# A change to a kernel

A Trainium2 kernel in raw Bass. Each change is traced through the code before it is run; then its result is given, and at the end why.

## The inputs

From the reference program:

~~~python
kernel_name = 'mk_cond_resid_d1_seqx_r2_3a38c0'
_drawn_inputs = setup_inputs
def setup_inputs(seed: int=0):
    np.random.seed(seed)
    _w = jnp.asarray
    def _rec_inputs():
        import jax
        import jax.numpy as jnp
        _rk = jax.random.key(seed)
        x = -0.0003929 + 0.9999 * jax.random.normal(jax.random.fold_in(_rk, 1), (8, 1024, 512), jnp.float32)
        _lenS = 1024 - jax.random.randint(jax.random.fold_in(_rk, 7), (8,), 0, max(1, 1024 // 4) + 1, jnp.int32)
        _lenS2 = 1024 - jax.random.randint(jax.random.fold_in(_rk, 8), (8,), 0, max(1, 1024 // 4) + 1, jnp.int32)
        itok_BxS_2_50255 = jax.random.randint(jax.random.fold_in(_rk, 11), (8, 1024), 2, 25128, jnp.int32)
        cond_1024 = -0.00920427 + 1.00102 * jax.random.normal(jax.random.fold_in(_rk, 12), (8, 512), jnp.float32)
        return (x, itok_BxS_2_50255, cond_1024)
    x, itok_BxS_2_50255, cond_1024 = _rec_inputs()
    def _L0_cond_setup():
        import jax, jax.numpy as jnp
        import numpy as np
        HASH_PRIME = 5099
        MIN_CAPACITY = 4
        key = jax.random.key(seed)
        ks = jax.random.split(key, 8)
        B, T, D, F, E = (8, 1024, 512, 1024, 16)
        return {'x': jax.random.normal(ks[0], (B, T, D), dtype=jnp.float32), 'token_ids': jax.random.randint(ks[1], (B, T), 0, 50257, dtype=jnp.int32), 'shift_state': jax.random.normal(ks[2], (B, D), dtype=jnp.float32), 'time_maa_k': jax.random.uniform(ks[3], (D,), dtype=jnp.float32), 'time_maa_r': jax.random.uniform(ks[4], (D,), dtype=jnp.float32), 'w_recept': jax.random.normal(ks[5], (D, D), dtype=jnp.float32) * 0.02, 'w_key': jax.random.normal(ks[6], (E, D, F), dtype=jnp.float32) * 0.02, 'w_value': jax.random.normal(ks[7], (E, F, D), dtype=jnp.float32) * 0.02}
    _L0_cond_all = _L0_cond_setup()
    _L0_cond_in = {k: v for k, v in _L0_cond_all.items() if k in ('time_maa_k', 'time_maa_r', 'w_recept', 'w_key', 'w_value')}
    del _L0_cond_all
    return {'x': x, 'itok_BxS_2_50255': itok_BxS_2_50255, 'cond_1024': cond_1024, 'L0_cond_time_maa_k': _L0_cond_in['time_maa_k'], 'L0_cond_time_maa_r': _L0_cond_in['time_maa_r'], 'L0_cond_w_recept': _L0_cond_in['w_recept'], 'L0_cond_w_key': _L0_cond_in['w_key'], 'L0_cond_w_value': _L0_cond_in['w_value']}
def setup_inputs(seed=0):
    import zlib
    import numpy as np
    out = dict(_drawn_inputs(seed))
    spreads = {}
    factors = {'cond_1024': 8.0, 'L0_cond_time_maa_r': 8.0, 'L0_cond_w_recept': 6.101}
    for name, (base, spread) in spreads.items():
        noise = np.random.default_rng([zlib.crc32(name.encode()), seed]).standard_normal(out[name].shape)
        drawn = base * np.exp(spread * noise) if base else spread * noise
        out[name] = jnp.asarray(drawn.astype(out[name].dtype))
    for name, factor in factors.items():
        out[name] = (out[name] * factor).astype(out[name].dtype)
    return out
~~~

## The kernel

This version passes the check below. Parts that the changes do not touch are left out, as marked.

~~~python
from contextlib import ExitStack
import concourse.bass as bass
from concourse import mybir
F32 = mybir.dt.float32
F32R = mybir.dt.float32r
BF16 = mybir.dt.bfloat16
I32 = mybir.dt.int32
ALU = mybir.AluOpType
ACT = mybir.ActivationFunctionType
AX_X = mybir.AxisListType.X
HASH_PRIME = 5099
P = 128
RAW_SLOTS = 3
H_SLOTS = 3
MIX_SLOTS = 3
def moe_token_shift(nc, xs, ids, maa_k, maa_r, w_recept, w_key, w_value, out):
    B, T = ids.shape
    E, D, F = w_key.shape
    N = B * T
    C = N // E
    J = N // P
    ST = C // P
# ... lines 23 to 32 stand in the diff
        def psum(name):
# ... lines 34 to 40 stand in the diff
        row_cur = sb("row_cur", [P, A], I32)
        row_prev = sb("row_prev", [P, A], I32)
        row_out = sb("row_out", [P, A], I32)
# ... lines 44 to 55 stand in the diff
        xk_lo = sb("xk_lo", [P, KD, C], F32R)
        xr_hi = sb("xr_hi", [P, KD, C], F32R)
        xr_lo = sb("xr_lo", [P, KD, C], F32R)
        hid = sb("hid", [P, H_SLOTS, C], F32)
# ... lines 60 to 127 stand in the diff
        s_raw = [sem(f"s_raw{i}") for i in range(RAW_SLOTS)]
        s_cur = [[sem(f"s_cur{b}{t}") for t in range(ST)] for b in range(2)]
# ... lines 130 to 141 stand in the diff
        s_whi = sem("s_whi")
        s_wlo = sem("s_wlo")
        s_dx = sem("s_dx")
        s_T = sem("s_T")
        s_xT = sem("s_xT")
        s_mix = sem("s_mix")
        s_xhi = sem("s_xhi")
        s_xlo = sem("s_xlo")
        s_R = sem("s_R")
        s_gate = sem("s_gate")
        s_U = sem("s_U")
        s_relu = sem("s_relu")
        s_sq = sem("s_sq")
        s_hhi = sem("s_hhi")
        s_hlo = sem("s_hlo")
        s_D = sem("s_D")
        s_y = sem("s_y")
        s_res = sem("s_res")
        wr_raw = raw[:, 0:2, :].rearrange("p s (h d) -> p (s h) d", d=D)
        block = ctx.enter_context(nc.Block())
        @block.sync
        def _(sp):
            sp.dma_start(id_i, ids.rearrange("b (q j) -> (b q) j", j=J)).then_inc(s_ids, 16)
# ... lines 165 to 170 left out
            value = w_value.rearrange("e (c i p) d -> e c p i d", p=P, i=FPC)
            for n in range(E * NCH):
                e, c = divmod(n, NCH)
                if n < 2:
                    sp.wait_ge(s_wrT, KD)
                if n >= RAW_SLOTS:
                    sp.wait_ge(s_wlo, n - RAW_SLOTS + 1)
                slot = raw[:, n % RAW_SLOTS, :]
                if c < KD:
                    sp.dma_start(slot, key[e, c]).then_inc(s_raw[n % RAW_SLOTS], 16)
                else:
                    sp.dma_start(slot.rearrange("p (i d) -> p i d", i=FPC),
# ... lines 183 to 242 stand in the diff
        def weight_dst(n, key, value):
            c = n % NCH
            return key[:, c, :] if c < KD else value[:, (c - KD) * FPC:(c - KD + 1) * FPC, :].rearrange(
                "p i d -> p (i d)")
        @block.scalar
        def _(act):
# ... lines 249 to 259 stand in the diff
                act.copy(xT[:, n % 2, :], tx[n % 2][:, :]).then_inc(s_xT, 1)
            def split_mix(e, k):
                for i, hi in enumerate((xr_hi, xk_hi)):
                    v = (e * KD + k) * 2 + i
                    act.wait_ge(s_mix, v + 1)
                    act.copy(hi[:, k, :], mix[:, v % MIX_SLOTS, :]).then_inc(s_xhi, 1)
            def relu(n):
                act.wait_ge(s_U, n + 1)
                if n >= H_SLOTS:
                    act.wait_ge(s_hlo, n - H_SLOTS + 1)
                act.activation(hid[:, n % H_SLOTS, :], acc[n % 4][:, :], ACT.Relu).then_inc(s_relu, 1)
            def split_hidden(n):
                act.wait_ge(s_sq, n + 1)
                act.copy(h_hi[:, n % KF, :], hid[:, n % H_SLOTS, :]).then_inc(s_hhi, 1)
            def sigmoid(e, t):
                act.wait_ge(s_R, e * ST + t + 1)
# ... lines 276 to 301 stand in the diff
                    relu(n)
                    if m > 0:
                        split_hidden(n - 1)
                    if m < NCH - KD:
# ... lines 306 to 382 stand in the diff
                                  wr_hi[:, k, :].bitcast(F32), ALU.subtract).then_inc(s_wrlo, 1)
            def split_weight(n):
# ... lines 385 to 390 stand in the diff
                dve.tensor_tensor(dxrow[:, t, :], dxrow[:, t, :], xrow[:, e % 2, t, :],
                                  ALU.subtract).then_inc(s_dx, 1)
            def mix_sum(e, k, i):
                n = e * KD + k
                v = 2 * n + i
                if i == 0:
                    dve.wait_ge(s_xT, n + 1)
                if v >= MIX_SLOTS:
                    dve.wait_ge(s_xlo, v - MIX_SLOTS + 1)
                dve.scalar_tensor_tensor(mix[:, v % MIX_SLOTS, :], td[n % 2][:, :],
                                         (maar, maak)[i][:, k:k + 1], xT[:, n % 2, :],
                                         ALU.mult, ALU.add).then_inc(s_mix, 1)
            def split_mix(e, k, i):
                v = (e * KD + k) * 2 + i
                dve.wait_ge(s_xhi, v + 1)
                dve.tensor_tensor((xr_lo, xk_lo)[i][:, k, :], mix[:, v % MIX_SLOTS, :],
                                  (xr_hi, xk_hi)[i][:, k, :].bitcast(F32), ALU.subtract).then_inc(s_xlo, 1)
            def square(n):
                dve.wait_ge(s_relu, n + 1)
                h = hid[:, n % H_SLOTS, :]
                dve.tensor_tensor(h, h, h, ALU.mult).then_inc(s_sq, 1)
            def split_hidden(n):
                dve.wait_ge(s_hhi, n + 1)
                dve.tensor_tensor(h_lo[:, n % KF, :], hid[:, n % H_SLOTS, :],
                                  h_hi[:, n % KF, :].bitcast(F32), ALU.subtract).then_inc(s_hlo, 1)
            def result(e, t):
                n = e * ST + t
                dve.wait_ge(s_D, n + 1)
                dve.scalar_tensor_tensor(gate[:, t, :], acc[t][:, :], mask[:, n:n + 1], gate[:, t, :],
                                         ALU.mult, ALU.mult).then_inc(s_y, 1)
# ... lines 421 to 448 stand in the diff
                    square(n)
                    if m > 0:
# ... lines 451 to 476 stand in the diff
                for k in range(KD):
                    bank = (tx[0], td[0], tx[1], td[1])[k]
                    for r in range(KD):
# ... lines 480 to 498 stand in the diff
                pe.matmul(bank[:, :], hi, m_lo, start=False, stop=False)
                return pe.matmul(bank[:, :], lo, m_hi, start=False, stop=last)
            def receptance(e, t):
                if e > 0:
                    pe.wait_ge(s_y, (e - 1) * ST + t + 1)
                for k in range(KD):
                    if t == 0:
                        pe.wait_ge(s_xlo, (e * KD + k) * 2 + 1)
                    rows = slice(t * P, (t + 1) * P)
                    mm = triple(acc[t], xr_hi[:, k, rows], xr_lo[:, k, rows], wr_hi[:, k, :], wr_lo[:, k, :],
                                k == 0, k == KD - 1)
                mm.then_inc(s_R, 1)
            def up(e, m):
                n = e * KF + m
                if m < ST:
                    pe.wait_ge(s_gate, e * ST + m + 1)
                else:
                    pe.wait_ge(s_relu, n - 3)
                cols = slice(m * P, (m + 1) * P)
                for k in range(KD):
                    if m == 0:
                        pe.wait_ge(s_wlo, e * NCH + k + 1)
                        pe.wait_ge(s_xlo, (e * KD + k) * 2 + 2)
# ... lines 522 to 528 stand in the diff
                    if t == 0:
                        if k % FPC == 0:
                            pe.wait_ge(s_wlo, e * NCH + KD + k // FPC + 1)
# ... lines 532 to 550 stand in the diff
            for t in range(ST):
                receptance(0, t)
# ... lines 553 to 569 stand in the diff
    from concourse import mybir as _mybir
    from concourse.bass_utils import run_bass_kernel_spmd as _run
    x = _np.asarray(inputs["x"])
    cond = _np.asarray(inputs["cond_1024"])
    B, T, D = x.shape
    arrays = {
        "xs": _np.concatenate([cond[:, None, :], x], axis=1).reshape(B * (T + 1), D),
        "token_ids": _np.ascontiguousarray(inputs["itok_BxS_2_50255"]),
        "time_maa_k": _np.ascontiguousarray(inputs["L0_cond_time_maa_k"]),
        "time_maa_r": _np.ascontiguousarray(inputs["L0_cond_time_maa_r"]),
        "w_recept": _np.ascontiguousarray(inputs["L0_cond_w_recept"]),
        "w_key": _np.ascontiguousarray(inputs["L0_cond_w_key"]),
# ... lines 582 to 584 left out
    args = [nc.dram_tensor(name, a.shape, _mybir.dt.from_np(a.dtype), kind="ExternalInput").ap()
            for name, a in arrays.items()]
    out = nc.dram_tensor("out", (B * T, D), _mybir.dt.float32, kind="ExternalOutput").ap()
    moe_token_shift(nc, *args, out)
    r = _run(nc, [arrays], core_ids=[0])
    return r.results[0]["out"].reshape(B, T, D)
~~~

## The check

Each version is built for the chip and then run in the instruction-level simulator with its race detector on. The run must end, and the outputs must be finite and agree with the reference within bounds. A version can fail by a data race, a semaphore race, a deadlock, NaN or inf, wrong values, a read of memory that it has not written, or a refusal by the build. The simulator fills memory that was never written with NaN and refuses most reads of bytes that still belong to an earlier tile. The race detector takes semaphore waits and drains, with what follows from them, as order. Queue order serves between TensorE's matmuls and transposes, except in the row-tile case below; on another engine it does not order a compute instruction's write after an earlier compute instruction's read, whatever the distance. It also counts as data races, when nothing orders them, two engines on one PSUM bank and 32-partition quadrant, reads included; two matmuls from different row tiles of one tiling mode into one bank and quadrant; and two Pool instructions in which different Q7 cores both read or both write the same 16 partitions, the cores being counted from each operand's start partition. A wait on an engine's compute instruction covers its earlier compute instructions. Most reads of SBUF or PSUM bytes last written under another tensor's name are refused, padding included.

## Change 1, to the kernel above

~~~diff
--- before.py
+++ after.py
@@ -23,10 +23,13 @@
     A = N // P
     KD, KF = D // P, F // P
     assert E & (E - 1) == 0 and E * C == N and T & (T - 1) == 0 and T % J == 0
-    assert D == 512 and F % P == 0 and ST == KD == 4 and KF == 8
+    assert D == 512 and F == 2 * D and ST == KD == 4 and KF == 8
+    unhash = pow(HASH_PRIME, -1, E)
     CHUNK = F
     FPC = CHUNK // D
     NCH = KD + KF // FPC
+    N_CONST = 7
+    ROUTE_TOTALS, ROUTE_DROPS = 7, 22
     with ExitStack() as ctx:
         def sb(name, shape, dt):
             return ctx.enter_context(nc.sbuf_tensor(name, shape, dt))
@@ -34,7 +37,7 @@
             return ctx.enter_context(nc.psum_tensor(name, [P, 512], F32))
         def sem(name):
             return ctx.enter_context(nc.semaphore(name))
-        ident = sb("ident", [P, P], F32)
+        ident = sb("ident", [P, P], F32R)
         maak = sb("maak", [P, KD], F32)
         maar = sb("maar", [P, KD], F32)
         mask = sb("mask", [P, A], F32)
@@ -44,12 +47,54 @@
         wr_hi = sb("wr_hi", [P, KD, D], F32R)
         wr_lo = sb("wr_lo", [P, KD, D], F32R)
         raw = sb("raw", [P, RAW_SLOTS, CHUNK], F32)
+        xrow = sb("xrow", [P, 2, ST, D], F32)
+        dxrow = sb("dxrow", [P, ST, D], F32)
+        with ExitStack() as routing:
+            def rt(name, shape, dt=F32):
+                return routing.enter_context(nc.sbuf_tensor(name, shape, dt))
+            identf = rt("identf", [P, P])
+            residue = rt("residue", [P, E, J], I32)
+            residue_b = rt("residue_b", [P, E, J], BF16)
+            segment = rt("segment", [P, E, J], BF16)
+            onehot = rt("onehot", [P, E, J], BF16)
+            cum = rt("cum", [P, E, J])
+            prod = rt("prod", [P, E, J])
+            tri = rt("tri", [P, P], BF16)
+            ones = rt("ones", [P, P], BF16)
+            totals = rt("totals", [P, E], BF16)
+            drop_total = rt("drop_total", [P, 1], BF16)
+            index_b = rt("index_b", [P, P, J], BF16)
+            index_j = rt("index_j", [P, J], BF16)
+            oh_b = rt("oh_b", [P, P, J], BF16)
+            oh_a = rt("oh_a", [P, A, J], BF16)
+            oh_aw = rt("oh_aw", [P, 2, A, J], BF16)
+            b_b = rt("b_b", [P, J], BF16)
+            a_b = rt("a_b", [P, J], BF16)
+            wide = {name: rt(name, [P, J], dt) for name, dt in (
+                ("id_i", I32), ("id_low", I32), ("id_low_b", BF16), ("e_i", I32), ("e_f", F32),
+                ("slot_keep", F32), ("within", F32), ("keep", F32), ("drop", F32), ("drop_cum", F32),
+                ("drop_rank", F32), ("slot_drop", F32), ("slot_diff", F32), ("slot_i", I32),
+                ("b_i", I32), ("a_i", I32), ("ones_j", F32))}
+            slot_base = rt("slot_base", [P, E])
+            off = rt("off", [P, E])
+            filled = rt("filled", [P, E])
+            empty = rt("empty", [P, E])
+            empty_incl = rt("empty_incl", [P, E])
+            empty_excl = rt("empty_excl", [P, E])
+            lane = rt("lane", [P, 1])
+            slot_pos = rt("slot_pos", [P, ST])
+            tok_j = rt("tok_j", [P, A])
+            tok_f = rt("tok_f", [P, A])
+            tok_i = rt("tok_i", [P, A], I32)
+            batch_i = rt("batch_i", [P, A], I32)
+            batch_f = rt("batch_f", [P, A])
+        id_i = wide["id_i"][:, :]
         wk_hi = sb("wk_hi", [P, KD, F], F32R)
         wk_lo = sb("wk_lo", [P, KD, F], F32R)
         wv_hi = sb("wv_hi", [P, KF, D], F32R)
         wv_lo = sb("wv_lo", [P, KF, D], F32R)
-        xrow = sb("xrow", [P, 2, ST, D], F32)
-        dxrow = sb("dxrow", [P, ST, D], F32)
+        rows_hi = wk_hi[:, :, :].rearrange("p t (i d) -> p t i d", i=2)
+        rows_lo = wk_lo[:, :, :].rearrange("p t (i d) -> p t i d", i=2)
         xT = sb("xT", [P, 2, C], F32)
         mix = sb("mix", [P, MIX_SLOTS, C], F32)
         xk_hi = sb("xk_hi", [P, KD, C], F32R)
@@ -60,68 +105,12 @@
         h_hi = sb("h_hi", [P, KF, C], F32R)
         h_lo = sb("h_lo", [P, KF, C], F32R)
         gate = sb("gate", [P, ST, D], F32)
-        xflat = xrow[:, :, :, :].rearrange("p a t d -> p (a t d)")
-        onehot = xflat[:, 0:E * J].rearrange("p (e j) -> p e j", e=E)
-        cum = xflat[:, E * J:2 * E * J].rearrange("p (e j) -> p e j", e=E)
-        prod = xflat[:, 2 * E * J:3 * E * J].rearrange("p (e j) -> p e j", e=E)
-        keepmask = xflat[:, 3 * E * J:4 * E * J].rearrange("p (e j) -> p e j", e=E)
-        small = gate[:, :, :].rearrange("p t d -> p (t d)")
-        cursor = [0]
-        def scratch(n, dt=F32):
-            at = cursor[0]
-            cursor[0] += n
-            v = small[:, at:at + n]
-            return v if dt == F32 else v.bitcast(dt)
-        id_i = scratch(J, I32)
-        e_i = scratch(J, I32)
-        e_f = scratch(J)
-        slot_keep = scratch(J)
-        within = scratch(J)
-        keep = scratch(J)
-        drop = scratch(J)
-        drop_cum = scratch(J)
-        drop_rank = scratch(J)
-        slot_drop = scratch(J)
-        slot_diff = scratch(J)
-        slot_f = scratch(J)
-        slot_i = scratch(J, I32)
-        b_i = scratch(J, I32)
-        a_i = scratch(J, I32)
-        b_f = scratch(J)
-        a_f = scratch(J)
-        iota_e = scratch(E)
-        slot_base = scratch(E)
-        off = scratch(E)
-        filled = scratch(E)
-        empty = scratch(E)
-        empty_incl = scratch(E)
-        empty_excl = scratch(E)
-        ones_j = scratch(J)
-        lane = scratch(1)
-        slot_pos = scratch(ST)
-        tok_j = scratch(A)
-        tok_f = scratch(A)
-        tok_i = scratch(A, I32)
-        batch_i = scratch(A, I32)
-        batch_f = scratch(A)
-        assert cursor[0] <= ST * D
-        bfs = dxrow[:, :, :].rearrange("p t d -> p (t d)").bitcast(BF16)
-        tri = bfs[:, 512:512 + P]
-        ones = bfs[:, 640:640 + P]
-        totals = bfs[:, 768:768 + E]
-        drop_total = bfs[:, 784:786]
-        iota_row = bfs[:, 800:800 + P]
-        OHS = 8
-        oh_b = mix[:, :, :].rearrange("p s c -> p (s c)").bitcast(BF16)[:, 0:OHS * P].rearrange(
-            "p (s b) -> p s b", s=OHS)
-        oh_a = hid[:, :, :].rearrange("p s c -> p (s c)").bitcast(BF16)[:, 0:OHS * 2 * A].rearrange(
-            "p (s h a) -> p s h a", s=OHS, h=2)
         acc = [psum(f"acc{i}") for i in range(4)]
         tx = [psum(f"tx{i}") for i in range(2)]
         td = [psum(f"td{i}") for i in range(2)]
         count_ps = acc[0]
         drop_ps = acc[1]
-        inv_ps = acc[2]
+        inv_ps = (acc[2], acc[3])
         s_ids = sem("s_ids")
         s_maa = sem("s_maa")
         s_wrec = [sem(f"s_wrec{k}") for k in range(KD)]
@@ -130,12 +119,17 @@
         s_prev = [sem(f"s_prev{t}") for t in range(ST)]
         s_scat = [[sem(f"s_scat{b}{t}") for t in range(ST)] for b in range(2)]
         s_zero = sem("s_zero")
+        s_table = sem("s_table")
         s_const = sem("s_const")
+        s_index = sem("s_index")
         s_route = sem("s_route")
         s_count = sem("s_count")
         s_oh = sem("s_oh")
         s_inv = sem("s_inv")
         s_rows = sem("s_rows")
+        s_ident = sem("s_ident")
+        s_rhi = sem("s_rhi")
+        s_rlo = sem("s_rlo")
         s_wrT = sem("s_wrT")
         s_wrhi = sem("s_wrhi")
         s_wrlo = sem("s_wrlo")
@@ -183,60 +177,70 @@
                                  value[e, c - KD]).then_inc(s_raw[n % RAW_SLOTS], 16)
         @block.gpsimd
         def _(pool):
-            pool.memset(ident[:, :], 0.0).then_inc(s_zero, 1)
-            pool.memset(tri, 1.0).then_inc(s_zero, 1)
-            pool.memset(ones, 1.0).then_inc(s_const, 1)
-            pool.memset(ones_j, 1.0).then_inc(s_const, 1)
-            pool.memset(keepmask, 1.0).then_inc(s_zero, 1)
-            pool.iota(iota_e, [[1, E]], base=0, channel_multiplier=0,
-                      allow_small_or_imprecise_dtypes=True).then_inc(s_const, 1)
-            pool.iota(slot_base, [[C, E]], base=-1, channel_multiplier=0,
-                      allow_small_or_imprecise_dtypes=True).then_inc(s_const, 1)
-            pool.iota(iota_row, [[1, P]], base=0, channel_multiplier=0,
-                      allow_small_or_imprecise_dtypes=True).then_inc(s_const, 1)
-            pool.iota(lane, [[0, 1]], base=0, channel_multiplier=1,
-                      allow_small_or_imprecise_dtypes=True).then_inc(s_const, 1)
-            pool.iota(slot_pos, [[P, ST]], base=0, channel_multiplier=1,
-                      allow_small_or_imprecise_dtypes=True).then_inc(s_const, 1)
+            small_ints = {"allow_small_or_imprecise_dtypes": True}
+            pool.iota(residue[:, :, :], [[unhash, E], [0, J]], base=0,
+                      channel_multiplier=0).then_inc(s_table, 1)
+            pool.memset(segment[:, :, :], 1.0).then_inc(s_zero, 1)
+            pool.wait_ge(s_zero, 1)
+            pool.memset(segment[:, :, 0:1], 0.0).then_inc(s_table, 1)
+            pool.memset(tri[:, :], 1.0).then_inc(s_zero, 1)
+            pool.memset(ones[:, :], 1.0).then_inc(s_const, 1)
+            pool.memset(identf[:, :], 0.0).then_inc(s_zero, 1)
+            pool.wait_ge(s_zero, 2)
+            pool.affine_select(out=tri[:, :], in_=tri[:, :], compare_op=ALU.is_gt, fill=0.0,
+                               base=0, pattern=[[1, P]], channel_multiplier=-1).then_inc(s_const, 1)
+            pool.iota(slot_base[:, :], [[C, E]], base=-1, channel_multiplier=0,
+                      **small_ints).then_inc(s_const, 1)
+            pool.memset(wide["ones_j"][:, :], 1.0).then_inc(s_const, 1)
+            pool.iota(lane[:, :], [[0, 1]], base=0, channel_multiplier=1,
+                      **small_ints).then_inc(s_const, 1)
+            pool.iota(slot_pos[:, :], [[P, ST]], base=0, channel_multiplier=1,
+                      **small_ints).then_inc(s_const, 1)
             pool.wait_ge(s_zero, 3)
-            pool.affine_select(out=ident[:, :], in_=ident[:, :], compare_op=ALU.not_equal, fill=1.0,
+            pool.affine_select(out=identf[:, :], in_=identf[:, :], compare_op=ALU.not_equal, fill=1.0,
                                base=0, pattern=[[-1, P]], channel_multiplier=1).then_inc(s_const, 1)
-            pool.affine_select(out=tri, in_=tri, compare_op=ALU.is_gt, fill=0.0,
-                               base=0, pattern=[[1, P]], channel_multiplier=-1).then_inc(s_const, 1)
-            pool.memset(keepmask[:, :, 0:1], 0.0).then_inc(s_const, 1)
+            pool.iota(index_j[:, :], [[1, J]], base=0, channel_multiplier=0,
+                      **small_ints).then_inc(s_index, 1)
+            pool.iota(index_b[:, :, :], [[1, P], [0, J]], base=0, channel_multiplier=0,
+                      **small_ints).then_inc(s_index, 1)
             def gather(e, t, rows, dst, s):
                 a = e * ST + t
                 pool.indirect_dma_start(dst, None, xs,
                                         bass.IndirectOffsetOnAxis(rows[:, a:a + 1], 0)).then_inc(s, 16)
-            def gather_prev(e):
+            def gather_prev(e, t):
                 if e > 0:
-                    pool.wait_ge(s_T, KD * e)
-                for t in range(ST):
-                    gather(e, t, row_prev, dxrow[:, t, :], s_prev[t])
-            def gather_cur(e):
-                for t in range(ST):
-                    if e >= 2:
-                        pool.wait_ge(s_scat[e % 2][t], 16 * (e // 2))
-                    gather(e, t, row_cur, xrow[:, e % 2, t, :], s_cur[e % 2][t])
+                    pool.wait_ge(s_rlo, 2 * (ST * (e - 1) + t + 1))
+                gather(e, t, row_prev, dxrow[:, t, :], s_prev[t])
+            def gather_cur(e, t):
+                if e >= 2:
+                    pool.wait_ge(s_scat[e % 2][t], 16 * (e // 2))
+                gather(e, t, row_cur, xrow[:, e % 2, t, :], s_cur[e % 2][t])
             def scatter(e, t):
                 a = e * ST + t
                 pool.wait_ge(s_res, e * ST + t + 1)
                 pool.indirect_dma_start(out, bass.IndirectOffsetOnAxis(row_out[:, a:a + 1], 0),
                                         xrow[:, e % 2, t, :], None).then_inc(s_scat[e % 2][t], 16)
             pool.wait_ge(s_rows, 1)
-            gather_prev(0)
-            gather_cur(0)
-            gather_cur(1)
-            gather_prev(1)
+            for t in range(ST):
+                gather_cur(0, t)
+                gather_prev(0, t)
+            pool.wait_ge(s_rows, 2)
+            for t in range(ST):
+                gather_cur(1, t)
+            for t in range(ST):
+                gather_prev(1, t)
             for e in range(E):
+                more = e + 2 < E
                 scatter(e, 0)
                 scatter(e, 1)
-                if e + 2 < E:
-                    gather_prev(e + 2)
                 scatter(e, 2)
+                if more:
+                    for t in range(ST):
+                        gather_prev(e + 2, t)
                 scatter(e, 3)
-                if e + 2 < E:
-                    gather_cur(e + 2)
+                if more:
+                    for t in range(ST):
+                        gather_cur(e + 2, t)
             for b in range(2):
                 for t in range(ST):
                     pool.wait_ge(s_scat[b][t], 16 * (E // 2))
@@ -249,11 +253,18 @@
             def split_weight(n):
                 e, c = divmod(n, NCH)
                 act.wait_ge(s_raw[n % RAW_SLOTS], 16 * (n // RAW_SLOTS + 1))
-                if e > 0 and c == 0:
-                    act.wait_ge(s_U, KF * e)
+                if c == 0:
+                    act.wait_ge(s_T, KD * (e + 1))
                 if e > 0 and c == KD:
                     act.wait_ge(s_D, ST * e)
                 act.copy(weight_dst(n, wk_hi, wv_hi), raw[:, n % RAW_SLOTS, :]).then_inc(s_whi, 1)
+            def split_rows(e):
+                if e > 0:
+                    act.wait_ge(s_U, KF * e)
+                for t in range(ST):
+                    act.wait_ge(s_dx, e * ST + t + 1)
+                    act.copy(rows_hi[:, t, 0, :], xrow[:, e % 2, t, :]).then_inc(s_rhi, 1)
+                    act.copy(rows_hi[:, t, 1, :], dxrow[:, t, :]).then_inc(s_rhi, 1)
             def copy_xT(e, k):
                 n = e * KD + k
                 act.wait_ge(s_T, n + 1)
@@ -276,26 +287,21 @@
                 if e > 0:
                     act.wait_ge(s_res, (e - 1) * ST + t + 1)
                 act.activation(gate[:, t, :], acc[t][:, :], ACT.Sigmoid).then_inc(s_gate, 1)
+            act.wait_ge(s_const, N_CONST)
+            act.copy(ident[:, :], identf[:, :]).then_inc(s_ident, 1)
             for k in range(KD):
                 act.wait_ge(s_wrT, k + 1)
                 act.copy(wr_hi[:, k, :], (tx[0], td[0], tx[1], td[1])[k][:, :]).then_inc(s_wrhi, 1)
-            for c in range(RAW_SLOTS):
-                split_weight(c)
-            def mixes(e, weights):
-                copy_xT(e, 0)
-                copy_xT(e, 1)
-                split_mix(e, 0)
-                split_mix(e, 1)
-                for k in (2, 3):
-                    if weights:
-                        split_weight(weights.pop(0))
+            def mixes(e):
+                split_rows(e)
+                for k in range(KD):
                     copy_xT(e, k)
                     split_mix(e, k)
-                for n in weights:
-                    split_weight(n)
+                for c in range(KD):
+                    split_weight(e * NCH + c)
                 for t in range(ST):
                     sigmoid(e, t)
-            mixes(0, [RAW_SLOTS])
+            mixes(0)
             for e in range(E):
                 for m in range(KF):
                     n = e * KF + m
@@ -306,77 +312,104 @@
                         split_weight(e * NCH + KD + m)
                 split_hidden(n)
                 if e + 1 < E:
-                    mixes(e + 1, [(e + 1) * NCH + c for c in range(KD)])
+                    mixes(e + 1)
         @block.vector
         def _(dve):
             steps = [0]
-            def step(ins):
+            v = {name: t[:, :] for name, t in wide.items()}
+            def step(ins, read_next=True):
                 steps[0] += 1
                 ins.then_inc(s_route, 1)
-                dve.wait_ge(s_route, steps[0])
-            def over_j(v):
-                return v.unsqueeze(2).to_broadcast([P, E, J])
-            def over_e(v):
-                return v.unsqueeze(1).to_broadcast([P, E, J])
+                if read_next:
+                    dve.wait_ge(s_route, steps[0])
+            def over_j(w):
+                return w[:, :].unsqueeze(2).to_broadcast([P, w.shape[1], J])
+            def over(w, n):
+                return w.unsqueeze(1).to_broadcast([P, n, J])
+            dve.wait_ge(s_table, 2)
+            step(dve.tensor_scalar(residue[:, :, :], residue[:, :, :], E - 1, None, ALU.bitwise_and))
+            step(dve.tensor_copy(residue_b[:, :, :], residue[:, :, :]), False)
             dve.wait_ge(s_ids, 16)
-            step(dve.tensor_scalar(e_i, id_i, E - 1, None, ALU.bitwise_and))
-            step(dve.tensor_scalar(e_i, e_i, HASH_PRIME % E, None, ALU.mult))
-            step(dve.tensor_scalar(e_i, e_i, E - 1, None, ALU.bitwise_and))
-            step(dve.tensor_copy(e_f, e_i))
-            dve.wait_ge(s_const, 10)
-            step(dve.tensor_tensor(onehot, over_e(e_f), over_j(iota_e), ALU.is_equal))
-            step(dve.tensor_tensor_scan(cum.rearrange("p e j -> p (e j)"),
-                                        keepmask.rearrange("p e j -> p (e j)"),
-                                        onehot.rearrange("p e j -> p (e j)"), 0.0, ALU.mult, ALU.add))
-            step(dve.tensor_copy(totals, cum[:, :, J - 1]))
+            step(dve.tensor_scalar(v["id_low"], v["id_i"], E - 1, None, ALU.bitwise_and))
+            step(dve.tensor_copy(v["id_low_b"], v["id_low"]))
+            step(dve.tensor_tensor(onehot[:, :, :], over(v["id_low_b"], E), residue_b[:, :, :],
+                                   ALU.is_equal))
+            step(dve.tensor_tensor_scan(cum[:, :, :].rearrange("p e j -> p (e j)"),
+                                        segment[:, :, :].rearrange("p e j -> p (e j)"),
+                                        onehot[:, :, :].rearrange("p e j -> p (e j)"), 0.0,
+                                        ALU.mult, ALU.add))
+            step(dve.tensor_copy(totals[:, :], cum[:, :, J - 1]), False)
+            assert steps[0] == ROUTE_TOTALS
+            step(dve.tensor_scalar(v["e_i"], v["id_low"], HASH_PRIME % E, None, ALU.mult))
+            step(dve.tensor_scalar(v["e_i"], v["e_i"], E - 1, None, ALU.bitwise_and))
+            step(dve.tensor_copy(v["e_f"], v["e_i"]), False)
+            dve.wait_ge(s_const, N_CONST)
             dve.wait_ge(s_count, 1)
-            step(dve.tensor_tensor(off, count_ps[:, 0:E], slot_base, ALU.add))
-            step(dve.tensor_tensor(cum, cum, over_j(off), ALU.add))
-            step(dve.tensor_tensor(prod, cum, onehot, ALU.mult))
-            step(dve.tensor_reduce(slot_keep, prod.rearrange("p e j -> p j e"), AX_X, ALU.add))
-            step(dve.scalar_tensor_tensor(within, e_f, -float(C), slot_keep, ALU.mult, ALU.add))
-            step(dve.tensor_scalar(keep, within, float(C), None, ALU.is_lt))
-            step(dve.tensor_scalar(drop, within, float(C), None, ALU.is_ge))
-            step(dve.tensor_tensor_scan(drop_cum, ones_j, drop, 0.0, ALU.mult, ALU.add))
-            step(dve.tensor_copy(drop_total[:, 0:1], drop_cum[:, J - 1:J]))
-            step(dve.tensor_scalar(filled, count_ps[:, E:2 * E], float(C), None, ALU.min))
-            step(dve.tensor_scalar(empty, filled, -1.0, float(C), ALU.mult, ALU.add))
-            step(dve.tensor_tensor_scan(empty_incl, ones_j[:, 0:E], empty, 0.0, ALU.mult, ALU.add))
-            step(dve.tensor_tensor(empty_excl, empty_incl, empty, ALU.subtract))
+            step(dve.tensor_tensor(off[:, :], count_ps[:, 0:E], slot_base[:, :], ALU.add), False)
+            step(dve.tensor_scalar(filled[:, :], count_ps[:, E:2 * E], float(C), None, ALU.min))
+            step(dve.tensor_tensor(cum[:, :, :], cum[:, :, :], over_j(off), ALU.add), False)
+            step(dve.tensor_scalar(empty[:, :], filled[:, :], -1.0, float(C), ALU.mult, ALU.add))
+            step(dve.tensor_tensor(prod[:, :, :], cum[:, :, :], onehot[:, :, :], ALU.mult), False)
+            step(dve.tensor_tensor_scan(empty_incl[:, :], v["ones_j"][:, 0:E], empty[:, :], 0.0,
+                                        ALU.mult, ALU.add))
+            step(dve.tensor_reduce(v["slot_keep"], prod[:, :, :].rearrange("p e j -> p j e"), AX_X,
+                                   ALU.add), False)
+            step(dve.tensor_tensor(empty_excl[:, :], empty_incl[:, :], empty[:, :], ALU.subtract))
+            step(dve.scalar_tensor_tensor(v["within"], v["e_f"], -float(C), v["slot_keep"],
+                                          ALU.mult, ALU.add))
+            step(dve.tensor_scalar(v["drop"], v["within"], float(C), None, ALU.is_ge))
+            step(dve.tensor_tensor_scan(v["drop_cum"], v["ones_j"], v["drop"], 0.0, ALU.mult, ALU.add))
+            step(dve.tensor_copy(drop_total[:, :], v["drop_cum"][:, J - 1:J]), False)
+            assert steps[0] == ROUTE_DROPS
+            step(dve.tensor_scalar(v["keep"], v["within"], float(C), None, ALU.is_lt), False)
             dve.wait_ge(s_count, 2)
-            step(dve.tensor_scalar(drop_rank, drop_cum, drop_ps[:, 0:1], -1.0, ALU.add, ALU.add))
-            step(dve.tensor_tensor(prod, over_e(drop_rank), over_j(empty_excl), ALU.is_ge))
-            step(dve.tensor_tensor(prod, prod, over_j(filled), ALU.mult))
-            step(dve.tensor_reduce(slot_drop, prod.rearrange("p e j -> p j e"), AX_X, ALU.add))
-            step(dve.tensor_tensor(slot_drop, slot_drop, drop_rank, ALU.add))
-            step(dve.tensor_tensor(slot_diff, slot_keep, slot_drop, ALU.subtract))
-            step(dve.tensor_tensor(slot_diff, slot_diff, keep, ALU.mult))
-            step(dve.tensor_tensor(slot_f, slot_diff, slot_drop, ALU.add))
-            step(dve.tensor_copy(slot_i, slot_f))
-            step(dve.tensor_scalar(b_i, slot_i, P - 1, None, ALU.bitwise_and))
-            step(dve.tensor_scalar(a_i, slot_i, P.bit_length() - 1, None, ALU.logical_shift_right))
-            step(dve.tensor_copy(b_f, b_i))
-            step(dve.tensor_copy(a_f, a_i))
-            for j in range(J):
-                if j >= OHS:
-                    dve.wait_ge(s_inv, j - OHS + 1)
-                dve.tensor_scalar(oh_b[:, j % OHS, :], iota_row, b_f[:, j:j + 1], None, ALU.is_equal)
-                dve.tensor_scalar(oh_a[:, j % OHS, 0, :], iota_row[:, 0:A], a_f[:, j:j + 1], lane,
-                                  ALU.is_equal, ALU.mult)
-                dve.tensor_scalar(oh_a[:, j % OHS, 1, :], iota_row[:, 0:A], a_f[:, j:j + 1], float(j),
-                                  ALU.is_equal, ALU.mult).then_inc(s_oh, 1)
-            dve.wait_ge(s_inv, J)
-            step(dve.tensor_copy(tok_j, inv_ps[:, A:2 * A]))
-            step(dve.scalar_tensor_tensor(tok_f, inv_ps[:, 0:A], float(J), tok_j, ALU.mult, ALU.add))
-            step(dve.tensor_copy(tok_i, tok_f))
-            step(dve.tensor_scalar(batch_i, tok_i, T.bit_length() - 1, None, ALU.logical_shift_right))
-            step(dve.tensor_copy(batch_f, batch_i))
-            step(dve.tensor_copy(row_out[:, :], tok_i))
-            step(dve.tensor_tensor(row_prev[:, :], tok_f, batch_f, ALU.add))
-            step(dve.scalar_tensor_tensor(row_cur[:, :], tok_f, 1.0, batch_f, ALU.add, ALU.add))
-            dve.tensor_tensor(mask[:, :].rearrange("p (e t) -> p e t", t=ST),
-                              slot_pos.unsqueeze(1).to_broadcast([P, E, ST]),
-                              filled.unsqueeze(2).to_broadcast([P, E, ST]), ALU.is_lt).then_inc(s_rows, 1)
+            step(dve.tensor_scalar(v["drop_rank"], v["drop_cum"], drop_ps[:, 0:1], -1.0,
+                                   ALU.add, ALU.add))
+            step(dve.tensor_tensor(prod[:, :, :], over(v["drop_rank"], E), over_j(empty_excl),
+                                   ALU.is_ge))
+            step(dve.tensor_tensor(prod[:, :, :], prod[:, :, :], over_j(filled), ALU.mult))
+            step(dve.tensor_reduce(v["slot_drop"], prod[:, :, :].rearrange("p e j -> p j e"), AX_X,
+                                   ALU.add))
+            step(dve.tensor_tensor(v["slot_drop"], v["slot_drop"], v["drop_rank"], ALU.add))
+            step(dve.tensor_tensor(v["slot_diff"], v["slot_keep"], v["slot_drop"], ALU.subtract))
+            step(dve.tensor_tensor(v["slot_diff"], v["slot_diff"], v["keep"], ALU.mult))
+            step(dve.tensor_tensor(v["slot_i"], v["slot_diff"], v["slot_drop"], ALU.add))
+            step(dve.tensor_scalar(v["a_i"], v["slot_i"], P.bit_length() - 1, None,
+                                   ALU.logical_shift_right), False)
+            step(dve.tensor_scalar(v["b_i"], v["slot_i"], P - 1, None, ALU.bitwise_and))
+            step(dve.tensor_copy(a_b[:, :], v["a_i"]), False)
+            step(dve.tensor_copy(b_b[:, :], v["b_i"]))
+            dve.wait_ge(s_index, 2)
+            def weigh_a(a0, a1):
+                step(dve.tensor_tensor(oh_a[:, a0:a1, :], over(a_b[:, :], a1 - a0), index_b[:, a0:a1, :],
+                                       ALU.is_equal))
+                step(dve.tensor_scalar(oh_aw[:, 0, a0:a1, :], oh_a[:, a0:a1, :], lane[:, 0:1], None,
+                                       ALU.mult), False)
+                dve.tensor_tensor(oh_aw[:, 1, a0:a1, :], oh_a[:, a0:a1, :],
+                                  over(index_j[:, :], a1 - a0), ALU.mult).then_inc(s_oh, 1)
+            def row_numbers(a0, a1, inv):
+                n = a1 - a0
+                f, i, bi, bf = (w[:, a0:a1] for w in (tok_f, tok_i, batch_i, batch_f))
+                step(dve.tensor_copy(tok_j[:, a0:a1], inv[:, n:2 * n]))
+                step(dve.scalar_tensor_tensor(f, inv[:, 0:n], float(J), tok_j[:, a0:a1],
+                                              ALU.mult, ALU.add))
+                step(dve.tensor_copy(i, f))
+                step(dve.tensor_scalar(bi, i, T.bit_length() - 1, None, ALU.logical_shift_right))
+                step(dve.tensor_copy(bf, bi))
+                step(dve.scalar_tensor_tensor(row_cur[:, a0:a1], f, 1.0, bf, ALU.add, ALU.add), False)
+                step(dve.tensor_tensor(row_prev[:, a0:a1], f, bf, ALU.add), False)
+                dve.tensor_copy(row_out[:, a0:a1], i).then_inc(s_rows, 1)
+            step(dve.tensor_tensor(oh_b[:, :, :], over(b_b[:, :], P), index_b[:, :, :], ALU.is_equal),
+                 False)
+            weigh_a(0, ST)
+            step(dve.tensor_tensor(mask[:, :].rearrange("p (e t) -> p e t", t=ST),
+                                   slot_pos[:, :].unsqueeze(1).to_broadcast([P, E, ST]),
+                                   filled[:, :].unsqueeze(2).to_broadcast([P, E, ST]), ALU.is_lt), False)
+            dve.wait_ge(s_inv, 1)
+            row_numbers(0, ST, inv_ps[0])
+            weigh_a(ST, A)
+            dve.wait_ge(s_inv, 2)
+            row_numbers(ST, A, inv_ps[1])
             for k in range(KD):
                 dve.wait_ge(s_wrhi, k + 1)
                 dve.tensor_tensor(wr_lo[:, k, :], (tx[0], td[0], tx[1], td[1])[k][:, :],
@@ -385,6 +418,12 @@
                 dve.wait_ge(s_whi, n + 1)
                 dve.tensor_tensor(weight_dst(n, wk_lo, wv_lo), raw[:, n % RAW_SLOTS, :],
                                   weight_dst(n, wk_hi, wv_hi).bitcast(F32), ALU.subtract).then_inc(s_wlo, 1)
+            def split_rows(e):
+                for t in range(ST):
+                    for i, row in enumerate((xrow[:, e % 2, t, :], dxrow[:, t, :])):
+                        dve.wait_ge(s_rhi, 2 * (e * ST + t) + i + 1)
+                        dve.tensor_tensor(rows_lo[:, t, i, :], row, rows_hi[:, t, i, :].bitcast(F32),
+                                          ALU.subtract).then_inc(s_rlo, 1)
             def diff(e, t):
                 dve.wait_ge(s_prev[t], 16 * (e + 1))
                 dve.wait_ge(s_cur[e % 2][t], 16 * (e // 2 + 1))
@@ -421,28 +460,20 @@
                 dve.wait_ge(s_y, n + 1)
                 dve.tensor_tensor(xrow[:, e % 2, t, :], gate[:, t, :], xrow[:, e % 2, t, :],
                                   ALU.add).then_inc(s_res, 1)
-            def mixes(e, between):
-                mix_sum(e, 0, 0)
-                mix_sum(e, 0, 1)
-                mix_sum(e, 1, 0)
-                split_mix(e, 0, 0)
-                mix_sum(e, 1, 1)
-                split_mix(e, 0, 1)
-                split_mix(e, 1, 0)
-                split_mix(e, 1, 1)
-                between[0]()
-                for k in (2, 3):
-                    mix_sum(e, k, 0)
-                    mix_sum(e, k, 1)
-                    split_mix(e, k, 0)
-                    split_mix(e, k, 1)
-                    between[k - 1]()
-            for c in range(RAW_SLOTS):
-                split_weight(c)
+            def mixes(e, after):
+                split_rows(e)
+                for k in range(KD):
+                    for i in range(2):
+                        mix_sum(e, k, i)
+                    for i in range(2):
+                        split_mix(e, k, i)
+                    after[k]()
+                for c in range(KD):
+                    split_weight(e * NCH + c)
             for t in range(ST):
                 diff(0, t)
             dve.wait_ge(s_maa, 32)
-            mixes(0, [lambda: split_weight(RAW_SLOTS), lambda: None, lambda: None])
+            mixes(0, [lambda: None] * KD)
             for e in range(E):
                 for m in range(KF):
                     n = e * KF + m
@@ -451,26 +482,17 @@
                         split_hidden(n - 1)
                     if m < NCH - KD:
                         split_weight(e * NCH + KD + m)
-                    elif e + 1 < E:
-                        diff(e + 1, m - (NCH - KD))
+                    elif e + 1 < E and m < NCH - KD + 2:
+                        for t in (0, 1):
+                            diff(e + 1, 2 * (m - (NCH - KD)) + t)
                 split_hidden(n)
-                if e + 1 == E:
+                if e + 1 < E:
+                    mixes(e + 1, [lambda: result(e, 0), lambda: result(e, 1), lambda: result(e, 2),
+                                  lambda: None])
+                    result(e, 3)
+                else:
                     for t in range(ST):
                         result(e, t)
-                    continue
-                w = (e + 1) * NCH
-                def after_pair():
-                    split_weight(w)
-                    result(e, 0)
-                def after_2():
-                    split_weight(w + 1)
-                    result(e, 1)
-                def after_3():
-                    split_weight(w + 2)
-                    result(e, 2)
-                    split_weight(w + 3)
-                    result(e, 3)
-                mixes(e + 1, [after_pair, after_2, after_3])
         @block.tensor
         def _(pe):
             def transpose_w_recept():
@@ -480,19 +502,20 @@
                         if k == 0:
                             pe.wait_ge(s_wrec[r], 16)
                         last = pe.transpose(bank[:, r * P:(r + 1) * P], wr_raw[:, r, k * P:(k + 1) * P],
-                                            ident[:, :])
+                                            identf[:, :])
                     last.then_inc(s_wrT, 1)
             def transposes(e, k):
                 n = e * KD + k
                 if n >= 2:
                     pe.wait_ge(s_mix, 2 * (n - 1))
                 for t in range(ST):
-                    if k == 0:
-                        pe.wait_ge(s_dx, e * ST + t + 1)
-                    pe.transpose(tx[n % 2][:, t * P:(t + 1) * P], xrow[:, e % 2, t, k * P:(k + 1) * P],
-                                 ident[:, :])
-                    last = pe.transpose(td[n % 2][:, t * P:(t + 1) * P], dxrow[:, t, k * P:(k + 1) * P],
-                                        ident[:, :])
+                    cols = slice(k * P, (k + 1) * P)
+                    for i, bank in enumerate((tx[n % 2], td[n % 2])):
+                        if k == 0:
+                            pe.wait_ge(s_rlo, 2 * (e * ST + t) + i + 1)
+                        into = bank[:, t * P:(t + 1) * P]
+                        pe.matmul(into, rows_hi[:, t, i, cols], ident[:, :], start=True, stop=False)
+                        last = pe.matmul(into, rows_lo[:, t, i, cols], ident[:, :], start=False, stop=True)
                 last.then_inc(s_T, 1)
             def triple(bank, hi, lo, m_hi, m_lo, first, last):
                 pe.matmul(bank[:, :], hi, m_hi, start=first, stop=False)
@@ -522,7 +545,7 @@
                     mm = triple(acc[m % 4], wk_hi[:, k, cols], wk_lo[:, k, cols], xk_hi[:, k, :],
                                 xk_lo[:, k, :], k == 0, k == KD - 1)
                 mm.then_inc(s_U, 1)
-            def down(e, t):
+            def down(e, t, half_way=None):
                 pe.wait_ge(s_relu, e * KF + 5 + t)
                 rows = slice(t * P, (t + 1) * P)
                 for k in range(KF):
@@ -532,19 +555,24 @@
                         pe.wait_ge(s_hlo, e * KF + k + 1)
                     mm = triple(acc[t], h_hi[:, k, rows], h_lo[:, k, rows], wv_hi[:, k, :], wv_lo[:, k, :],
                                 k == 0, k == KF - 1)
+                    if k == KF // 2 - 1 and half_way:
+                        half_way()
                 mm.then_inc(s_D, 1)
-            pe.wait_ge(s_const, 10)
+            pe.wait_ge(s_const, N_CONST)
+            pe.wait_ge(s_route, ROUTE_TOTALS)
+            pe.matmul(count_ps[:, 0:E], tri[:, :], totals[:, :], start=True, stop=True)
+            pe.matmul(count_ps[:, E:2 * E], ones[:, :], totals[:, :], start=True,
+                      stop=True).then_inc(s_count, 1)
             transpose_w_recept()
-            pe.wait_ge(s_route, 7)
-            pe.matmul(count_ps[:, 0:E], tri, totals, start=True, stop=True)
-            pe.matmul(count_ps[:, E:2 * E], ones, totals, start=True, stop=True).then_inc(s_count, 1)
-            pe.wait_ge(s_route, 16)
-            pe.matmul(drop_ps[:, 0:1], tri, drop_total[:, 0:1], start=True, stop=True).then_inc(s_count, 1)
-            for j in range(J):
-                pe.wait_ge(s_oh, j + 1)
-                pe.matmul(inv_ps[:, 0:2 * A], oh_b[:, j % OHS, :],
-                          oh_a[:, j % OHS, :, :].rearrange("p h a -> p (h a)"),
-                          start=(j == 0), stop=(j == J - 1)).then_inc(s_inv, 1)
+            pe.wait_ge(s_route, ROUTE_DROPS)
+            pe.matmul(drop_ps[:, 0:1], tri[:, :], drop_total[:, :], start=True, stop=True).then_inc(s_count, 1)
+            for n, (a0, a1) in enumerate(((0, ST), (ST, A))):
+                pe.wait_ge(s_oh, n + 1)
+                for j in range(J):
+                    mm = pe.matmul(inv_ps[n][:, 0:2 * (a1 - a0)], oh_b[:, :, j], oh_aw[:, :, a0:a1, j],
+                                   start=(j == 0), stop=(j == J - 1))
+                mm.then_inc(s_inv, 1)
+            pe.wait_ge(s_ident, 1)
             pe.wait_ge(s_wrlo, KD)
             for k in range(KD):
                 transposes(0, k)
@@ -553,17 +581,18 @@
             for e in range(E):
                 for m in range(KF):
                     up(e, m)
-                more = e + 1 < E
-                if more:
-                    transposes(e + 1, 0)
-                    transposes(e + 1, 1)
+                if e + 1 == E:
+                    for t in range(ST):
+                        down(e, t)
+                    continue
+                down(e, 0)
+                down(e, 1, lambda: transposes(e + 1, 0))
+                transposes(e + 1, 1)
+                down(e, 2, lambda: transposes(e + 1, 2))
+                transposes(e + 1, 3)
+                down(e, 3)
                 for t in range(ST):
-                    down(e, t)
-                    if more and t < 2:
-                        transposes(e + 1, 2 + t)
-                if more:
-                    for t in range(ST):
-                        receptance(e + 1, t)
+                    receptance(e + 1, t)
 def kernel(**inputs):
     import numpy as _np
     import concourse.bacc as _bacc
~~~

### Trace

1. Hunks in order:
 - Asserts: `F == 2 * D`, `unhash`, `N_CONST = 7`, `ROUTE_TOTALS, ROUTE_DROPS = 7, 22`.
 - `ident` becomes F32R. `xrow`/`dxrow` move ahead of a nested `routing` stack, whose bytes later tensors reuse. `rows_hi`/`rows_lo` are views of `wk_hi`/`wk_lo`.
 - `inv_ps` becomes (acc[2], acc[3]). New semaphores: `s_table`, `s_index`, `s_ident`, `s_rhi`, `s_rlo`.
 - Pool: new constants, and gathers reordered.
 - ACT: `split_rows`, `ident` copy, weights split after the mixes.
 - DVE: routing with `read_next=False` steps, wide one-hots, `split_rows`, new `mixes`.
 - PE: count matmuls first, two inverse groups, transposes as F32R matmul pairs, transposes inside `down`.

2. Space. J=64, A=64, E=16, C=512. Persistent tensors before the scratch: 512+16+16+256+768+8192+8192+12288+16384+8192 = 54816. Then wk/wv 65536, xT 4096, mix 6144, xk/xr 32768, hid 6144, h 32768, gate 8192. Total 210464 bytes against about 208 KiB, and padding of the two 16-byte tensors adds 32. The sum holds the same tensors as before. Routing peak is about 54816+83200, lower. It fits.

3. What does the scratch (about 83200 bytes) lie under? wk_hi 0–16384, wk_lo to 32768, wv_hi to 49152, wv_lo to 65536, xT to 69632, mix to 75776, then most of xk_hi. `identf` sits at the start of wk_hi, and its last readers are `act.copy(ident...)` and the w_recept transposes. The first overwriter is ACT `split_rows(0)`, behind `act.wait_ge(s_dx, 1)`. An ACT write after an ACT read needs a real wait. DVE waits `s_wrhi` (ACT copies after the ident copy) before `diff(0,0)` increments `s_dx`, so the wait carries it. The transposes are covered by `s_wrT` 4. Closed.

4. Other aliases. `oh_b`/`oh_aw` are read by PE up to `s_inv` 2, which DVE waits before `row_numbers(ST, A)`, hence before any `s_dx`. DVE scratch reads precede `s_dx`. DVE's own first overwrite, `rows_lo`, waits `s_rhi`, which follows `s_dx`, so its earlier reads are ordered. wv, xT, mix and xk_hi writes come further down that chain. Pool scratch writes end in `s_const` 7 and `s_index` 2, both waited by DVE. Gathers into xrow/dxrow and weight DMAs into raw touch no scratch. Every aliased tensor is written under its new name before being read.

5. Constant counts. `s_const`: ones, tri, slot_base, ones_j, lane, slot_pos, identf = 7. `s_zero`: segment 1, tri 2, identf 3; the waits 1, 2, 3 stand after those instructions on one engine. `segment[:, :, 0:1]` follows wait 1. `s_table` 2 covers residue and segment.

6. Hash. 5099 mod 16 = 11, inverse 3. Residue is 3e & 15, compared with id & 15: e=1 gives 3, and 3·11=33, &15=1. Correct. Bf16 holds all values used (≤128).

7. Step numbers: residue 1, residue_b 2, id_low 3, id_low_b 4, onehot 5, scan 6, totals 7, matching the assert. Then e_i 8, 9; e_f 10; off 11; filled 12 (wait); cum 13; empty 14 (wait); prod 15; empty_incl 16 (wait); slot_keep 17; empty_excl 18 (wait); within 19; drop 20; drop_cum 21; drop_total 22, matching.
 Does an unwaited step feed the next? off(11) is read at 13 after wait 12. cum(13) is read at 15 after wait 14. prod(15) is read at 17 after wait 16. slot_keep(17) is read at 19 after wait 18. keep(23) is read at 30 after waits from 24 on. a_i(32) is read at 34 after wait 33. The prod rewrite at 25 follows the read at 17, which was waited. Closed.

8. Inverse. oh_b step 36 is covered by wait 37, and `s_oh` by the last write. Stationary `oh_b[:, :, j]` is [128,128] with step 64. Moving `oh_aw[:, :, a0:a1, j]` is [128,2,4], then [128,2,60], giving 8 and 120 columns in a 2-D output. Element counts agree and order is (h,a), matching `inv[:, 0:n]` and `inv[:, n:2*n]`. Whether the builder accepts differing rank is not printed; no shown rule forbids it. Token = lane·64 + j, exact. PE's second group writes acc[3] and DVE's first `row_numbers` reads acc[2]: separate banks. `row_numbers` last inc covers row_cur/row_prev.

9. Transposes. hi with start=True, then lo with start=False, into the same 128 columns. The PSUM page of the Trainium skill says a start clears the whole bank's bits but no data. Each pair finishes before the next start in its bank, so t=0 data survives t=1. `down`'s open group is in acc[t], another bank. F32R operands are written as F32R by ACT and DVE. Bank reuse: transpose n waits `s_mix` 2(n-1), covering mix n-2 and its ACT copy of tx through `s_xT`.

10. wk reuse. `split_rows(e)` waits `s_U` KF·e, so the ups of e-1 have read wk_hi/lo and xk. Weights at c==0 wait `s_T` KD·(e+1), after all four transposes. DVE's reads of rows_hi precede `s_rlo`, hence `s_T`; its wk_lo writes wait `s_whi`. ACT writing xr_hi again follows the same `s_U`, with receptance earlier on PE.

11. dxrow/xrow reuse. `gather_prev(1, 0)` waits `s_rlo` 2: the DVE reads of xrow and dxrow t=0 are done, and ACT's through `s_rhi`. `gather_prev(15, 3)` waits 2·(4·14+4)=120, exactly the increments of experts 0–14. gather_cur(2,t) waits `s_scat` 16, after scatter(0,t). Result writes xrow only after s_D, later than ACT's row reads.

12. Deadlock in a middle trip, e to e+1. PE: down 0, half of down 1, T0, rest, T1, half of down 2, T2, rest, T3, down 3, receptances. DVE: split_rows(e+1), mix 0, result 0 (down 0 precedes T0), mix 1, result 1, mix 2, result 2, mix 3, four weights, result 3. T2 needs mix 0; T3 needs mix 1. Neither needs a later result. result 2 needs down 2, which waits on nothing after T2. ACT's weights need T3, ahead of down 3. Receptance(e+1,3) needs result 3's `s_y`, which DVE reaches. Mix slot v waits `s_xlo` v-2: for v=2n+1 that is 2n-1, already split. Pool's gather_prev(e+2) follows scatter(e,2), and its `s_rlo` comes from split_rows(e+1), ahead. diff(e+2) comes in the next loop. Last trip: e=15 takes plain downs and results. No cycle.

13. Forecast: no fault is found. The riskiest new access is ACT's `split_rows(0)` write over `identf` and the other scratch under wk_hi; `act.wait_ge(s_dx, e * ST + t + 1)`, with DVE's earlier `s_wrhi` and `s_inv` waits behind it, closes it. The remaining doubt is the builder's view of the strided 3-D moving operand.

Verdict before the run: it passes the check (chance of passing: 84 in 100).

### Result

The version passed the check.

## Why change 1 passed

A near version read memory that it had not written, or went out of bounds:

~~~text
RuntimeError: Attempt to read data for sbuf tensor oh_aw (id: 31) accessed memory that's potentially conflicting with
  - xrow (line 35, 
~~~

From that version to this one:

~~~diff
--- before.py
+++ after.py
@@ -48,4 +48,6 @@
         wr_lo = sb("wr_lo", [P, KD, D], F32R)
         raw = sb("raw", [P, RAW_SLOTS, CHUNK], F32)
+        xrow = sb("xrow", [P, 2, ST, D], F32)
+        dxrow = sb("dxrow", [P, ST, D], F32)
         with ExitStack() as routing:
             def rt(name, shape, dt=F32):
@@ -94,6 +96,4 @@
         rows_hi = wk_hi[:, :, :].rearrange("p t (i d) -> p t i d", i=2)
         rows_lo = wk_lo[:, :, :].rearrange("p t (i d) -> p t i d", i=2)
-        xrow = sb("xrow", [P, 2, ST, D], F32)
-        dxrow = sb("dxrow", [P, ST, D], F32)
         xT = sb("xT", [P, 2, C], F32)
         mix = sb("mix", [P, MIX_SLOTS, C], F32)
~~~

The easiest place to break is the early gather. Pool waits only `s_rows` 1 and then issues `gather_cur(0, t)` and `gather_prev(0, t)`. `s_rows` 1 comes from `row_numbers(0, ST, inv_ps[0])`, before `weigh_a(ST, A)` writes `oh_aw` and before PE's second inverse group reads it. No wait holds the gathers until the routing scratch is dead.

What keeps this right is placement: `xrow` and `dxrow` are allocated before `with ExitStack() as routing:`, so their bytes never belong to scratch.

The near version allocates them after `wv_lo`. Counted from the scratch start, `xrow` then covers bytes 65536 to 81920, while `oh_aw` covers about 60608 to 76992. The message names exactly this pair, a read of `oh_aw` against `xrow`. That the read is PE's second group is likely, as the message does not name the instruction.

The tensors still laid over scratch (`wk_hi` to `xk_hi`) are first written behind `s_dx`, which DVE raises only after `s_inv` 2 and its `s_wrhi` waits. The rule comes from the check: most reads of bytes last written under another tensor's name are refused. On a chip the near version's gathered rows could overwrite live one-hots (not run).

The trace in hindsight. The forecast was right. Step 4 decided it: "Gathers into xrow/dxrow and weight DMAs into raw touch no scratch", with step 3 ordering the first writes over scratch behind `s_dx`. Neither step said that the gathers start while scratch is live, and step 13 ranked `split_rows(0)` as the riskiest access instead. The recount of steps 7 and 22, the 54816 and 210464 bytes, and Pool's last `s_rlo` wait of 120 agrees with the code. Step 8 left open whether the builder takes the strided `oh_aw[:, :, a0:a1, j]` operand; the result settles that it does.

To carry over. When scratch shares bytes with later tensors and a DMA is started before the scratch's last read, check that the DMA's destination is allocated outside the shared region, or that a wait covers that last read.
